# A change to a kernel

A Trainium2 kernel in Tile for eight cores. Each change is traced through the code before it is run; then its result is given, and at the end why.

## The inputs

From the reference program:

~~~python
kernel_name = 'mk_macaron_d1_jaxref_r8_32f7de'
~~~

The reference program's inputs, by name, type and shape, before any split over the cores:

~~~text
L0_attn_x: bfloat16 [8, 512, 128]
L0_attn_q_w: bfloat16 [128, 128]
L0_attn_q_b: bfloat16 [128]
L0_attn_kv_w: bfloat16 [128, 256]
L0_attn_kv_b: bfloat16 [256]
L0_attn_o_w: bfloat16 [128, 128]
L0_attn_o_b: bfloat16 [128]
L0_ffn_ln_gamma: bfloat16 [128]
L0_ffn_ln_beta: bfloat16 [128]
L0_ffn_abel_w: bfloat16 [128, 128]
L0_ffn_abel_b: bfloat16 [128]
L0_ffn_moe_gate_w: bfloat16 [128, 8]
L0_ffn_moe_gate_b: bfloat16 [8]
L0_ffn_ew1: bfloat16 [8, 128, 256]
L0_ffn_eb1: bfloat16 [8, 256]
L0_ffn_ew2: bfloat16 [8, 256, 128]
L0_ffn_eb2: bfloat16 [8, 128]
L0_ffn_gens: bfloat16 [3, 128, 128]
L0_ffn_gc_w: bfloat16 [256, 1]
L0_ffn_gc_b: bfloat16 [1]
~~~

## The kernel

This version passes the check below.

~~~python
import heapq
import math
import ml_dtypes
import numpy as np
from concourse import bass, mybir
F32 = mybir.dt.float32
BF = mybir.dt.bfloat16
HF = mybir.dt.float16
AF = mybir.ActivationFunctionType
ALU = mybir.AluOpType
AX = mybir.AxisListType
P = 128
T = 512
NT = 4
NH = 16
HD = 8
E = 8
EPS = 1e-5
SQ = 4
_S177 = math.sqrt(177.0)
X3 = 2.0 / 3.0
X1 = X3 * (1 + _S177) / 88
X2 = X3 * (1 + _S177) / 352
X4 = (-271 + 29 * _S177) / (315 * X3)
X5 = 11 * (-1 + _S177) / (1260 * X3)
X6 = 11 * (-9 + _S177) / (5040 * X3)
X7 = (89 - _S177) / (5040 * X3 * X3)
Y2 = (857 - 58 * _S177) / 630
def input_shard_spec():
    return {"L0_attn_x": (("core_a", "core_b", "hbm"), None, None)}
class K:
    pass
def _consts():
    k = np.arange(P)
    ca = np.zeros((P, 2 * P), np.float16)
    ca[:, 0:P] = np.eye(P)
    ca[:, P:] = k[:, None] <= k[None, :]
    t = np.arange(T)
    cb = np.zeros((19, 3, 512), np.float32)
    cb[0:3, 0] = np.stack([np.ones(T), (t // 16) * 16, t % 16])
    for i in range(16):
        cb[3 + i, 0] = (t % 256) // 16 == i
    slope = np.arange(1, NH + 1) / NH
    cq = cb[:, 1].reshape(19, NH, 32)
    ck = cb[:, 2].reshape(19, NH, 32)
    cq[0, :, 10] = slope
    cq[0, :, 11] = slope
    cq[1, :, 8] = -1
    cq[2, :, 9] = -1
    ck[0, :, 8] = slope
    ck[0, :, 9] = slope
    ck[1, :, 10] = 1
    ck[2, :, 11] = 1
    for i in range(16):
        cq[3 + i, :, 12 + i] = 1
        ck[3 + i, :, 12:12 + i] = -30000.0
    return ca, cb.reshape(19, 1536).astype(np.float16)
def kernel(tc, ins, outs):
    with tc.sbuf_pool(name="w", bufs=1) as wp, tc.sbuf_pool(name="act", bufs=1) as ap, \
         tc.sbuf_pool(name="rot", bufs=2) as rp, tc.psum_pool(name="ps", bufs=1) as pp:
        _Kernel(tc, ins, outs, wp, ap, rp, pp).build()
class _Kernel:
    def __init__(self, tc, ins, outs, wp, ap, rp, pp):
        self.tc, self.nc, self.out = tc, tc.nc, outs[0]
        self.I = {k[3:]: v for k, v in ins.items()}
        self.wp, self.ap, self.rp, self.pp = wp, ap, rp, pp
        self.ev, self.parked, self.now = {}, {}, 0.0
    def m(self, shape, dt, name):
        return self.pp.tile(shape, dt, name=name, tag="m", bufs=4)
    def s(self, shape, dt, name):
        return self.pp.tile(shape, dt, name=name, tag="s", bufs=2)
    def fire(self, name):
        self.ev[name] = self.now
        for i, g in self.parked.pop(name, []):
            heapq.heappush(self.heap, (self.now, i, g))
    def run(self, stages):
        self.heap = [(t, i, g) for i, (t, g) in enumerate(stages)]
        heapq.heapify(self.heap)
        while self.heap:
            t, i, g = heapq.heappop(self.heap)
            self.now = t
            v = next(g, None)
            if v is None:
                continue
            if isinstance(v, str):
                if v in self.ev:
                    heapq.heappush(self.heap, (max(t, self.ev[v]), i, g))
                else:
                    self.parked.setdefault(v, []).append((i, g))
            else:
                heapq.heappush(self.heap, (t + v, i, g))
        assert not self.parked, list(self.parked)
    def gelu(self, **kw):
        self.nc.scalar.activation(func=AF.Gelu, **kw)
    def exp(self, **kw):
        self.nc.scalar.activation(func=AF.Exp, **kw)
    def loads(self):
        nc, I, wp = self.nc, self.I, self.wp
        row = lambda a: a.rearrange("(o p) -> o p", o=1)
        ca_np, cb_np = _consts()
        wt = lambda shape, name, dt=BF: wp.tile(shape, dt, name=name)
        self.x = x = self.ap.tile([P, 2, 2, P], BF, name="x")
        xr = I["attn_x"][0].rearrange("(h p t) c -> p h t c", h=2, t=2)
        ca = wt([P, 2 * P], "ca", HF)
        self.ew1, self.ew2 = ew1, ew2 = wt([P, E, 2 * P], "ew1"), wt([P, E, 2, P], "ew2")
        self.brow = brow = wt([1, 3 * P + 32], "brow")
        gw, gens = wt([P, E], "gw"), wt([P, 3, P], "gens")
        self.gcab, self.gcb = gcab, gcb = wt([P, P], "gcab"), wt([P, 1], "gcb")
        self.eb2, self.abw = eb2, abw = wt([E, P], "eb2"), wt([P, P], "abw")
        rows, erow = wt([4, P], "rows"), wt([E, P, 2], "erow")
        warm = wp.tile([P, 1], F32, name="warm")
        nc.vector.memset(warm[:], 0.0)
        nc.scalar.activation(out=warm[:], in_=warm[:], func=AF.Gelu)
        self.dum = wt([P, P], "dum")
        nc.vector.memset(self.dum[:], 0.0)
        self.ones = ones = wp.tile([1, P], BF, name="ones")
        nc.vector.memset(ones[:], 1.0)
        self.mhalf = wp.tile([P, NT], F32, name="mhalf")
        nc.vector.memset(self.mhalf[:], -0.5)
        idx = nc.vector.partition_id() % 3
        w1 = lambda a, b: nc.sync.dma_start(out=ew1[:, a:b], in_=I["ffn_ew1"][a:b].rearrange("e p h -> p e h"))
        w2 = lambda a, b: nc.sync.dma_start(out=ew2[:, a:b], in_=I["ffn_ew2"][a:b].rearrange("e (p c) d -> p e c d", c=2))
        nc.sync.dma_start(out=x[:, 0], in_=xr[:, 0])
        nc.sync.dma_start(out=ca[:], in_=nc.inline_tensor(ca_np, "ca_c")[:, :])
        nc.gpsimd.dma_start(out=rows[0:1, :], in_=row(I["ffn_ln_gamma"]))
        nc.gpsimd.dma_start(out=rows[1:2, :], in_=row(I["ffn_ln_beta"]))
        nc.gpsimd.dma_start(out=rows[2:4, :], in_=I["ffn_gc_w"].rearrange("(c p) o -> (c o) p", p=P))
        self.gbb = gbb = wt([P, E], "gbb")
        nc.gpsimd.dma_start(out=gbb[:], in_=row(I["ffn_moe_gate_b"]).broadcast_to([P, E]))
        nc.sync.dma_start(out=gens[:], in_=I["ffn_gens"].rearrange("n p c -> p n c"))
        nc.sync.dma_start(out=erow[:], in_=I["ffn_eb1"].rearrange("e (p c) -> e p c", c=2))
        w1(0, 2)
        nc.sync.dma_start(out=gw[:], in_=I["ffn_moe_gate_w"][:, :])
        nc.sync.dma_start(out=x[:, 1], in_=xr[:, 1])
        w2(0, 2)
        w1(2, 4)
        nc.sync.dma_start(out=eb2[:], in_=I["ffn_eb2"][:, :])
        w2(2, 4)
        w1(4, 8)
        w2(4, 8)
        sd = nc.sync.dma_start
        sd(out=abw[:], in_=I["ffn_abel_w"][:, :])
        sd(out=brow[:, 0:P], in_=row(I["ffn_abel_b"]))
        sd(out=gcab[:], in_=I["ffn_gc_w"][0:P].rearrange("p o -> o p").broadcast_to([P, P]))
        sd(out=gcb[:], in_=row(I["ffn_gc_b"]).broadcast_to([P, 1]))
        self.qw, self.kvw, self.ow = qw, kvw, ow = wt([P, P], "qw"), wt([P, 2 * P], "kvw"), wt([P, P], "ow")
        self.cb, self.qbr = cb, qbr = wt([19, 3, 512], "cb", HF), wt([1, 2, P], "qbr")
        sd(out=qw[:], in_=I["attn_q_w"][:, :])
        sd(out=kvw[:], in_=I["attn_kv_w"][:, :])
        sd(out=cb[:].rearrange("p a b -> p (a b)"), in_=nc.inline_tensor(cb_np, "cb_c")[:, :])
        sd(out=qbr[:, 0, :], in_=row(I["attn_q_b"]))
        sd(out=qbr[:, 1, :], in_=row(I["attn_kv_b"][0:P]))
        sd(out=brow[:, P + 32:2 * P + 32], in_=row(I["attn_kv_b"][P:2 * P]))
        sd(out=ow[:], in_=I["attn_o_w"][:, :])
        sd(out=brow[:, 2 * P + 32:3 * P + 32], in_=row(I["attn_o_b"]))
        self.identb = ca[:, 0:P]
        self.idx, self.gens = idx, gens
        self.ident = wp.tile([P, P], F32, name="ident")
        nc.gpsimd.tensor_copy(out=self.ident[:], in_=self.identb)
        self.cols = wp.tile([P, 20], F32, name="cols")
        self.gw32 = wp.tile([P, E], F32, name="gw32")
        self.tri = wp.tile([P, P], BF, name="tri")
        self.erow, self.rows, self.gw, self.ca = erow, rows, gw, ca
        self.Rb = wp.tile([P, P + 1], HF, name="Rb")
    def cols_stage(self):
        nc = self.nc
        yield 0.0
        ct = self.m([P, 20], F32, "ct")
        for c in range(2):
            nc.tensor.matmul(ct[:, 8 * c:8 * c + 8], lhsT=self.erow[:, :, c], rhs=self.identb[0:E, 0:E], start=True, stop=True)
        nc.tensor.matmul(ct[:, 16:20], lhsT=self.rows[:], rhs=self.identb[0:4, 0:4], start=True, stop=True)
        nc.scalar.copy(out=self.cols[:], in_=ct[:])
        nc.scalar.copy(out=self.gw32[:], in_=self.gw[:])
    def attn_consts(self):
        nc, wp = self.nc, self.wp
        yield 0.0
        nc.gpsimd.tensor_copy(out=self.tri[:], in_=self.ca[:, P:2 * P])
        sc = 1.0 / math.sqrt(HD)
        self.qwp = wp.tile([P, NH, 32], HF, name="qwp")
        self.kwp = wp.tile([P, NH, 32], HF, name="kwp")
        self.vaug = self.ap.tile([P, NT, NH, 16], HF, name="vaug")
        nc.gpsimd.memset(self.qwp[:], 0.0)
        nc.gpsimd.memset(self.kwp[:], 0.0)
        nc.gpsimd.memset(self.vaug[:], 1.0)
        hd = lambda a: a.rearrange("p (h d) -> p h d", d=HD)
        self.crhs = self.cb[:, 0, :]
        self.cq = self.cb[:, 1, :].rearrange("p (h d) -> p h d", d=32)
        self.ck = self.cb[:, 2, :].rearrange("p (h d) -> p h d", d=32)
        nc.gpsimd.tensor_scalar(out=self.qwp[:, :, 0:HD], in0=hd(self.qw[:]), scalar1=sc, scalar2=0.0, op0=ALU.mult, op1=ALU.add)
        nc.gpsimd.tensor_copy(out=self.kwp[:, :, 0:HD], in_=hd(self.kvw[:, 0:P]))
        nc.gpsimd.tensor_scalar(out=self.cq[0:1, :, 0:HD], in0=hd(self.qbr[:, 0, :]), scalar1=sc, scalar2=0.0, op0=ALU.mult, op1=ALU.add)
        nc.gpsimd.tensor_copy(out=self.ck[0:1, :, 0:HD], in_=hd(self.qbr[:, 1, :]))
    def expm(self):
        nc, wp, tc = self.nc, self.wp, self.tc
        yield 0.0
        g = wp.tile([P, 2, P], F32, name="g32")
        nc.vector.tensor_scalar(out=g[:, 0, :], in0=self.gens[:, bass.ds(self.idx, 1), :].rearrange("p o c -> p (o c)"),
                                scalar1=2.0 ** -SQ, scalar2=None, op0=ALU.mult)
        tp = self.m([P, P], F32, "ext")
        nc.tensor.transpose(tp[:], g[:, 0, :], self.ident[:])
        yield 0.3
        nc.scalar.copy(out=g[:, 1, :], in_=tp[:])
        def prod(l, r):
            ps = self.m([P, 2, P], F32, "exps")
            nc.tensor.matmul(ps[:, 0, :], lhsT=l[:, 1, :], rhs=r[:, 0, :], start=True, stop=True)
            nc.tensor.matmul(ps[:, 1, :], lhsT=r[:, 0, :], rhs=l[:, 1, :], start=True, stop=True)
            return ps
        t2 = lambda n: wp.tile([P, 2, P], F32, name=n)
        stt = nc.vector.scalar_tensor_tensor
        rA, tA = t2("ex_rA"), t2("ex_tA")
        u, a2, l, r, t0 = t2("ex_u"), t2("ex_a2"), t2("ex_l"), t2("ex_r"), t2("ex_t")
        yield 0.3
        a2p = prod(g, g)
        yield 0.7
        nc.scalar.copy(out=a2[:], in_=a2p[:])
        stt(out=u[:], in0=a2p[:], scalar=X2 / X1, in1=g[:], op0=ALU.mult, op1=ALU.add)
        i4 = wp.tile([P, P], F32, name="ex_i4")
        nc.gpsimd.tensor_scalar(out=i4[:], in0=self.ident[:], scalar1=X4, scalar2=0.0, op0=ALU.mult, op1=ALU.add)
        nc.gpsimd.tensor_scalar(out=rA[:], in0=g[:], scalar1=X5, scalar2=0.0, op0=ALU.mult, op1=ALU.add)
        for k in range(2):
            nc.gpsimd.tensor_tensor(out=rA[:, k, :], in0=rA[:, k, :], in1=i4[:], op=ALU.add)
        yield 0.5
        a4p = prod(a2, u)
        l0 = t2("ex_l0")
        nc.gpsimd.tensor_scalar(out=l0[:], in0=a2[:], scalar1=X3, scalar2=0.0, op0=ALU.mult, op1=ALU.add)
        stt(out=rA[:], in0=a2[:], scalar=X6, in1=rA[:], op0=ALU.mult, op1=ALU.add)
        yield 0.7
        stt(out=l[:], in0=a4p[:], scalar=X1, in1=l0[:], op0=ALU.mult, op1=ALU.add)
        stt(out=r[:], in0=a4p[:], scalar=X7 * X1, in1=rA[:], op0=ALU.mult, op1=ALU.add)
        for k in range(2):
            nc.gpsimd.tensor_tensor(out=tA[:, k, :], in0=g[:, k, :], in1=self.ident[:], op=ALU.add)
        yield 0.8
        a8p = prod(l, r)
        stt(out=tA[:], in0=a2[:], scalar=Y2, in1=tA[:], op0=ALU.mult, op1=ALU.add)
        yield 0.7
        nc.vector.tensor_tensor(out=t0[:], in0=a8p[:], in1=tA[:], op=ALU.add)
        cur = t0
        for s_ in range(SQ - 1):
            yield 0.4
            ps = prod(cur, cur)
            yield 0.6
            cur = t2("ex_s%d" % s_)
            nc.scalar.copy(out=cur[:, 0, :], in_=ps[:, 0, :])
            nc.vector.tensor_copy(out=cur[:, 1, :], in_=ps[:, 1, :])
        yield 0.4
        ps = prod(cur, cur)
        yield 0.6
        send = wp.tile([P, P], F32, name="ex_send")
        nc.vector.tensor_copy(out=send[:], in_=ps[:, bass.ds((2 - self.idx) // 2, 1), :].rearrange("p o c -> p (o c)"))
        yield 0.3
        allE = wp.tile([P, 8, P], F32, name="allE")
        with tc.collective(replica_groups=[list(range(8))], shared_outs=[allE[:]], sems=1) as cc:
            (recv,) = cc.sems
            cc.remote_dma_broadcast_einops(allE[:], send[:], remote_sem=recv, repeat="R p f -> S p R f")
            cc.wait_inc(recv, 16, acquire=[allE[:]])
        yield 4.4
        vps = self.m([P, P], F32, "vps")
        nc.tensor.matmul(vps[:], lhsT=allE[:, 1, :], rhs=allE[:, 0, :], start=True, stop=True)
        yield 0.5
        v = wp.tile([P, P], F32, name="ex_v")
        nc.vector.tensor_copy(out=v[:], in_=vps[:])
        yield 0.3
        rps = self.m([P, 2, P], F32, "rps")
        nc.tensor.matmul(rps[:, 1, :], lhsT=allE[:, 2, :], rhs=v[:], start=True, stop=True)
        nc.tensor.matmul(rps[:, 0, :], lhsT=v[:], rhs=allE[:, 2, :], start=True, stop=True)
        yield 0.5
        rT = wp.tile([P, P], F32, name="rT")
        nc.vector.tensor_copy(out=rT[:], in_=rps[:, 1, :])
        nc.scalar.copy(out=self.Rb[:, 0:P], in_=rps[:, 0, :])
        yield 0.3
        rg = self.m([P, 1], F32, "rg")
        nc.tensor.matmul(rg[:], lhsT=rT[:], rhs=self.cols[:, 19:20], start=True, stop=True)
        nc.vector.tensor_copy(out=self.Rb[:, P:P + 1], in_=rg[:])
        yield 0.4
        self.fire("R")
    def stats(self, xin):
        nc = self.nc
        mv = self.rp.tile([P, 2, 2], F32, name="mv", bufs=4)
        st = self.rp.tile([P, 2, 6], F32, name="st", bufs=3)
        for t in range(2):
            nc.vector.bn_stats(out=st[:, t, :], in_=xin[:, t, :])
        for t in range(2):
            nc.vector.bn_aggr(out=mv[:, t, :], in_=st[:, t, :])
        return mv
    def rsqrt_affine(self, mv, a, b, name):
        nc = self.nc
        v = self.rp.tile([P, 2], F32, name="v_" + name)
        r = self.rp.tile([P, 2], F32, name="r_" + name)
        nc.vector.tensor_scalar(out=v[:], in0=mv[:, :, 1], scalar1=a, scalar2=b, op0=ALU.mult, op1=ALU.add)
        nc.gpsimd.tensor_tensor(out=r[:], in0=v[:], in1=self.mhalf[:, 0:2], op=ALU.pow)
        return r
    def ffn_tiles(self, nt, n):
        ap = self.ap
        F = K()
        F.nt, F.n = nt, n
        F.xnT = ap.tile([P, nt, P], HF, name="xnT" + n)
        F.xnf = ap.tile([P, nt, P], F32, name="xnf" + n)
        F.w = ap.tile([P, nt, E], F32, name="wgt" + n)
        F.wb = ap.tile([P, nt, E], HF, name="wb" + n)
        F.base = ap.tile([P, nt, P], F32, name="base" + n)
        F.ab = ap.tile([P, nt, P], HF, name="ab" + n)
        F.agl = ap.tile([P, nt], F32, name="agl" + n)
        F.ms = ap.tile([P, nt, P], HF, name="ms" + n)
        F.mv = {}
        return F
    def ffn_norm(self, F, xin, t0, act, ev):
        nc, rp = self.nc, self.rp
        yield 0.0
        F.mv[t0] = mv = self.stats(xin)
        rr = self.rsqrt_affine(mv, 1.0 + EPS, EPS * EPS, "rr")
        yield 1.7
        z = rp.tile([P, 2, P], F32, name="zf")
        zt = self.m([P, 2, P], F32, "zt")
        for t in range(2):
            nc.vector.tensor_scalar(out=z[:, t, :], in0=xin[:, t, :], scalar1=mv[:, t, 0:1], scalar2=rr[:, t:t + 1],
                                    op0=ALU.subtract, op1=ALU.mult)
            nc.tensor.transpose(zt[:, t, :], z[:, t, :], self.ident[:])
        yield 0.9
        g, b = self.cols[:, 16:17], self.cols[:, 17:18]
        xnT, xnf = F.xnT[:, t0:t0 + 2], F.xnf[:, t0:t0 + 2]
        nc.vector.tensor_scalar(out=xnf, in0=zt[:], scalar1=g, scalar2=b, op0=ALU.mult, op1=ALU.add)
        if act:
            nc.scalar.activation(out=xnT, in_=zt[:], func=AF.Identity, scale=g, bias=b)
        else:
            nc.vector.tensor_scalar(out=xnT, in0=zt[:], scalar1=g, scalar2=b, op0=ALU.mult, op1=ALU.add)
        yield 0.5
        self.fire(ev)
    def ffn_base(self, F, xin, t0):
        nc, rp = self.nc, self.rp
        yield 0.0
        mv = F.mv[t0]
        r = self.rsqrt_affine(mv, 1.0, EPS, "r")
        ca = rp.tile([P, 2], F32, name="ca_")
        cb = rp.tile([P, 2], F32, name="cb_")
        nc.gpsimd.tensor_scalar(out=ca[:], in0=r[:], scalar1=0.5, scalar2=1.0, op0=ALU.mult, op1=ALU.add)
        nc.gpsimd.tensor_tensor(out=cb[:], in0=r[:], in1=mv[:, :, 0], op=ALU.mult)
        nc.gpsimd.tensor_scalar(out=cb[:], in0=cb[:], scalar1=-0.5, scalar2=0.0, op0=ALU.mult, op1=ALU.add)
        for t in range(2):
            yield 1.0
            nc.gpsimd.tensor_scalar(out=F.base[:, t0 + t, :], in0=xin[:, t, :], scalar1=ca[:, t:t + 1], scalar2=cb[:, t:t + 1],
                                    op0=ALU.mult, op1=ALU.add)
    def ffn_gate(self, F, evs, done):
        nc, rp, nt = self.nc, self.rp, F.nt
        yield 0.0
        lg = self.m([P, nt, E], F32, "lg")
        for h in range(nt // 2):
            yield evs[h]
            for t in range(2 * h, 2 * h + 2):
                nc.tensor.matmul(lg[:, t, :], lhsT=F.xnf[:, t, :], rhs=self.gw32[:], start=True, stop=True)
        yield 0.4
        l = rp.tile([P, nt, E], F32, name="l%d" % nt)
        nc.vector.tensor_tensor(out=l[:], in0=lg[:], in1=self.gbb[:].unsqueeze(1).to_broadcast([P, nt, E]), op=ALU.add)
        m8 = rp.tile([P, nt, 8], F32, name="m8%d" % nt)
        for t in range(nt):
            nc.vector.max(out=m8[:, t, :], in_=l[:, t, :])
        th = rp.tile([P, nt], F32, name="th%d" % nt)
        w2 = rp.tile([P, nt], F32, name="w2%d" % nt)
        nc.vector.tensor_tensor(out=th[:], in0=m8[:, :, 0], in1=m8[:, :, 1], op=ALU.subtract)
        nc.scalar.activation(out=th[:], in_=th[:], func=AF.Tanh, scale=0.5)
        yield 0.6
        w = F.w
        wa = rp.tile([P, nt, E], F32, name="wa%d" % nt)
        bc = lambda a: a.to_broadcast([P, nt, E])
        tt = nc.vector.tensor_tensor
        tt(out=wa[:], in0=l[:], in1=bc(m8[:, :, 0:1]), op=ALU.is_ge)
        tt(out=w[:], in0=l[:], in1=bc(m8[:, :, 1:2]), op=ALU.is_ge)
        nc.vector.tensor_scalar(out=w2[:], in0=th[:], scalar1=-0.5, scalar2=0.5, op0=ALU.mult, op1=ALU.add)
        tt(out=wa[:], in0=wa[:], in1=bc(th[:].unsqueeze(2)), op=ALU.mult)
        tt(out=w[:], in0=w[:], in1=bc(w2[:].unsqueeze(2)), op=ALU.mult)
        tt(out=w[:], in0=w[:], in1=wa[:], op=ALU.add)
        nc.vector.tensor_copy(out=F.wb[:], in_=w[:])
        yield 0.8
        self.fire(done)
    def ffn_experts(self, F, start, after, gate, done):
        nc, rp, nt = self.nc, self.rp, F.nt
        K_ = 4 // nt
        W = nt * P
        yield start
        if after:
            yield after
        xn = F.xnT[:].rearrange("p t c -> p (t c)")
        hs, ps = [], []
        def hid(u):
            hp = self.s([P, K_, 2, W], F32, "hp")
            h = rp.tile([P, K_, 2, W], HF, name="h", bufs=3)
            for k in range(K_):
                e = K_ * u + k
                for c in range(2):
                    nc.tensor.matmul(hp[:, k, c, :], lhsT=self.ew1[:, e, :].rearrange("p (j c) -> p c j", c=2)[:, c, :], rhs=xn,
                                     start=True, stop=True)
            for k in range(K_):
                e = K_ * u + k
                for c in range(2):
                    self.gelu(out=h[:, k, c, :], in_=hp[:, k, c, :], bias=self.cols[:, 8 * c + e:8 * c + e + 1])
            hs.append(h)
        def proj(u):
            eo = self.m([P, K_, nt, P], F32, "eo")
            for k in range(K_):
                for t in range(nt):
                    for c in range(2):
                        nc.tensor.matmul(eo[:, k, t, :], lhsT=hs[u][:, k, c, t * P:(t + 1) * P], rhs=self.ew2[:, K_ * u + k, c, :],
                                         start=(c == 0), stop=(c == 1))
            p = rp.tile([P, K_, nt, P], HF, name="p", bufs=3)
            wv = F.w[:, :, K_ * u:K_ * u + K_].rearrange("p t e -> p e t").unsqueeze(3).to_broadcast([P, K_, nt, P])
            nc.vector.tensor_tensor(out=p[:], in0=eo[:], in1=wv, op=ALU.mult)
            ps.append(p)
        def fold(u):
            for k in range(K_):
                for t in range(nt):
                    nc.tensor.matmul(mt[:, t, :], lhsT=ps[u][:, k, t, :], rhs=self.identb, start=False,
                                     stop=(u == U - 1 and k == K_ - 1 and t == nt - 1))
        U = E // K_
        dt = 1.2 if nt == 4 else 1.5
        hid(0)
        yield 0.3
        hid(1)
        yield gate
        wt = self.m([E, nt, P], HF, "wt")
        for t in range(nt):
            nc.tensor.transpose(wt[:, t, :], F.wb[:, t, :], self.identb)
        wT = rp.tile([E, nt, P], HF, name="wT%d" % nt)
        nc.vector.tensor_copy(out=wT[:], in_=wt[:])
        mt = self.m([P, nt, P], F32, "mt")
        yield dt - 0.3
        for u in range(U):
            if u + 2 < U:
                hid(u + 2)
            else:
                if u + 2 == U:
                    abp = self.s([P, nt, P], F32, "abp")
                    for t in range(nt):
                        nc.tensor.matmul(abp[:, t, :], lhsT=F.xnT[:, t, :], rhs=self.abw[:], start=True, stop=False)
                        nc.tensor.matmul(abp[:, t, :], lhsT=self.ones[:], rhs=self.brow[:, 0:P], start=False, stop=True)
                    self.gelu(out=F.ab[:], in_=abp[:])
                    tmp = rp.tile([P, nt, P], F32, name="tmp%d" % nt, bufs=1)
                    nc.gpsimd.tensor_tensor(out=tmp[:], in0=F.ab[:], in1=self.gcab[:].unsqueeze(1).to_broadcast([P, nt, P]), op=ALU.mult)
            proj(u)
            if u == 0:
                nc.tensor.matmul(mt[:].rearrange("p t c -> p (t c)"), lhsT=self.eb2[:], rhs=wT[:].rearrange("p t c -> p (t c)"),
                                 start=True, stop=False)
            else:
                fold(u - 1)
            yield dt
        self.fire(done)
        fold(U - 1)
        for h in range(nt // 2):
            nc.vector.tensor_copy(out=F.ms[:, 2 * h:2 * h + 2], in_=mt[:, 2 * h:2 * h + 2])
        nc.vector.tensor_reduce(out=F.agl[:], in_=tmp[:], axis=AX.X, op=ALU.add)
        nc.vector.tensor_scalar(out=F.agl[:], in0=F.agl[:], scalar1=self.gcb[:], scalar2=None, op0=ALU.add)
        yield 0.6
        self.fire("ms" + F.n)
    def ffn_tail(self, F, t0, xout, ev, done):
        nc, rp = self.nc, self.rp
        for e in ev:
            yield e
        mo = self.m([P, 2, P + 1], F32, "mo")
        for t in range(2):
            nc.tensor.matmul(mo[:, t, :], lhsT=F.ms[:, t0 + t, :], rhs=self.Rb[:], start=True, stop=True)
        yield 0.4
        gl = rp.tile([P, 2], F32, name="gl")
        gm = rp.tile([P, 2], F32, name="gm")
        ga = rp.tile([P, 2], F32, name="ga")
        nc.vector.tensor_tensor(out=gl[:], in0=mo[:, :, P], in1=F.agl[:, t0:t0 + 2], op=ALU.add)
        nc.scalar.activation(out=gl[:], in_=gl[:], func=AF.Tanh, scale=0.5)
        yield 0.5
        nc.vector.tensor_scalar(out=ga[:], in0=gl[:], scalar1=-0.25, scalar2=0.25, op0=ALU.mult, op1=ALU.add)
        nc.vector.tensor_scalar(out=gm[:], in0=gl[:], scalar1=0.25, scalar2=0.25, op0=ALU.mult, op1=ALU.add)
        for t in range(2):
            base = F.base[:, t0 + t, :]
            nc.vector.scalar_tensor_tensor(out=base, in0=F.ab[:, t0 + t, :], scalar=ga[:, t:t + 1], in1=base,
                                           op0=ALU.mult, op1=ALU.add)
            nc.vector.scalar_tensor_tensor(out=xout[:, t, :], in0=mo[:, t, 0:P], scalar=gm[:, t:t + 1], in1=base,
                                           op0=ALU.mult, op1=ALU.add)
        yield 1.3
        self.fire(done)
    def attn_pre(self, xin, hf, ev, act):
        nc, rp, ap = self.nc, self.rp, self.ap
        yield ev
        mv = self.stats(xin)
        r = self.rsqrt_affine(mv, 1.0, EPS, "ra")
        yield 1.7
        z = rp.tile([P, 2, P], HF, name="za")
        zt = self.m([P, 2, P], HF, "zta")
        for t in range(2):
            nc.vector.tensor_scalar(out=z[:, t, :], in0=xin[:, t, :], scalar1=mv[:, t, 0:1], scalar2=r[:, t:t + 1],
                                    op0=ALU.subtract, op1=ALU.mult)
            nc.tensor.transpose(zt[:, t, :], z[:, t, :], self.identb)
        xT = rp.tile([P, 2 * P], HF, name="xT")
        nc.vector.tensor_copy(out=xT[:].rearrange("c (p t) -> c t p", t=2), in_=zt[:])
        yield 1.2
        ts = slice(hf * 256, hf * 256 + 256)
        for g in range(4):
            qk = self.m([P, 2, 256], F32, "qk")
            for i, (w_, c_) in enumerate(((self.qwp, self.cq), (self.kwp, self.ck))):
                nc.tensor.matmul(qk[:, i, :], lhsT=c_[:, 4 * g:4 * g + 4, :].rearrange("p a b -> p (a b)"), rhs=self.crhs[:, ts], start=True, stop=False)
                nc.tensor.matmul(qk[:, i, :], lhsT=w_[:, 4 * g:4 * g + 4, :].rearrange("p a b -> p (a b)"), rhs=xT[:], start=False, stop=True)
            qkt = ap.tile([P, 2, 256], HF, name="qkt%d_%d" % (g, hf))
            if g % 2 == 1 and act:
                nc.scalar.copy(out=qkt[:], in_=qk[:])
            else:
                nc.vector.tensor_copy(out=qkt[:], in_=qk[:])
            self.qk[hf].append(qkt)
            if g == 0:
                vp = self.m([P, 2, P], F32, "vp")
                for t in range(2):
                    nc.tensor.matmul(vp[:, t, :], lhsT=xT[:, t * P:(t + 1) * P], rhs=self.kvw[:, P:2 * P], start=True, stop=False)
                    nc.tensor.matmul(vp[:, t, :], lhsT=self.ones[:], rhs=self.brow[:, P + 32:2 * P + 32], start=False, stop=True)
                nc.vector.tensor_copy(out=self.vaug[:, 2 * hf:2 * hf + 2, :, 0:HD], in_=vp[:].rearrange("p t (h d) -> p t h d", d=HD))
            self.fire("qk%d_%d" % (g, hf))
            yield 0.7
    def attn_core(self, hf, after, done):
        nc, rp = self.nc, self.rp
        if after:
            yield after
        yp = self.m([P, NH, 2, 16], F32, "yp")
        chunks = [(hp, kh) for hp in range(NH // 2) for kh in range(hf + 1)]
        loc, mask = {}, []
        def tri():
            d = mask.pop()[:].rearrange("p j (k q) -> p j k q", k=2)[:, :, :, 0:P]
            nc.vector.tensor_tensor(out=d, in0=d, in1=self.tri[:].unsqueeze(1).unsqueeze(1).to_broadcast([P, 2, 2, P]), op=ALU.mult)
        def pv(hp):
            for jj in range(2):
                h = 2 * hp + jj
                for qi in range(2):
                    last = 2 * hf + qi
                    for i in range(last + 1):
                        tl, off = loc[hp, i]
                        o = off + qi * P
                        nc.tensor.matmul(yp[:, h, qi, 0:9], lhsT=tl[:, jj, o:o + P], rhs=self.vaug[:, i, h, 0:9],
                                         start=(i == 0), stop=(i == last))
        for n, (hp, kh) in enumerate(chunks):
            g, j0 = hp // 2, 2 * (hp % 2)
            diag = kh == hf
            K_ = 28 if diag else 12
            w = 384 if diag else 512
            yield "qk%d_%d" % (g, hf)
            sp = self.s([P, 2, T], F32, "sp")
            pt = rp.tile([P, 2, T], BF, name="pt", bufs=8)
            for kk in range(2):
                q0 = P * kk if diag else 0
                for jj in range(2):
                    r = 32 * (j0 + jj)
                    nc.tensor.matmul(sp[:, jj, 256 * kk:256 * kk + 256 - q0], lhsT=self.qk[kh][g][r:r + K_, 1, kk * P:(kk + 1) * P],
                                     rhs=self.qk[hf][g][r:r + K_, 0, q0:256], start=True, stop=True)
                loc[hp, 2 * kh + kk] = (pt, 256 * kk - q0)
            self.exp(out=pt[:, :, 0:w], in_=sp[:, :, 0:w])
            if mask:
                tri()
            if diag:
                mask.append(pt)
            if n >= 2 and chunks[n - 2][0] != chunks[n - 1][0]:
                pv(chunks[n - 2][0])
            yield 0.8 if diag else 1.0
        self.fire(done)
        tri()
        for hp in range(NH // 2 - (2 if hf == 0 else 1), NH // 2):
            pv(hp)
        self.yp[hf] = yp
        yield 0.5
        self.fire("y%d" % hf)
    def attn_post(self, hf, xin, xout, done):
        nc, rp = self.nc, self.rp
        yield "y%d" % hf
        yp = self.yp[hf]
        rs = rp.tile([P, NH, 2], F32, name="rs")
        yield 0.4
        nc.vector.reciprocal(out=rs[:], in_=yp[:, :, :, 8])
        yn = rp.tile([P, 2, NH, HD], HF, name="yn")
        yt = self.m([P, 2, P], HF, "yt")
        for t in range(2):
            nc.vector.tensor_tensor(out=yn[:, t], in0=yp[:, :, t, 0:HD], in1=rs[:, :, t:t + 1].to_broadcast([P, NH, HD]), op=ALU.mult)
            nc.tensor.transpose(yt[:, t, :], yn[:, t].rearrange("p h d -> p (h d)"), self.identb)
        yT = rp.tile([P, 2 * P], HF, name="yT")
        nc.vector.tensor_copy(out=yT[:], in_=yt[:].rearrange("p t c -> p (t c)"))
        op_ = self.m([P, 2, P], F32, "op_")
        yv = yT[:].rearrange("c (p t) -> c t p", t=2)
        for t in range(2):
            nc.tensor.matmul(op_[:, t, :], lhsT=yv[:, t, :], rhs=self.ow[:], start=True, stop=False)
            nc.tensor.matmul(op_[:, t, :], lhsT=self.ones[:], rhs=self.brow[:, 2 * P + 32:3 * P + 32], start=False, stop=True)
        nc.vector.tensor_tensor(out=xout, in0=op_[:], in1=xin, op=ALU.add)
        yield 3.2
        self.fire(done)
    def gather(self, xo, hf, ev):
        nc, tc = self.nc, self.tc
        yield ev
        yield 0.0
        every = self.ap.tile([P, 8, 2 * P], BF, name="every%d" % hf)
        with tc.collective(replica_groups=[list(range(8))], shared_outs=[every[:]], sems=1) as cc:
            (recv,) = cc.sems
            cc.remote_dma_broadcast_einops(every[:], xo[:].rearrange("p t c -> p (t c)"), remote_sem=recv, repeat="R p f -> S p R f")
            cc.wait_inc(recv, 16, acquire=[every[:]])
        o = self.out[:, hf * 256:hf * 256 + 256, :].rearrange("r (p t) c -> p r (t c)", t=2)
        for q in range(2):
            nc.sync.dma_start(out=o[:, 4 * q:4 * q + 4], in_=every[:, 4 * q:4 * q + 4])
    def build(self):
        with self.tc.manual_schedule():
            self.plan()
    def chain(self, *gens):
        for g in gens:
            yield from g
    def when(self, ev, g):
        yield ev
        yield from g
    def dummy(self, n):
        yield 0.0
        d = self.m([P, P], F32, "dump")
        for _ in range(n):
            self.nc.tensor.matmul(d[:], lhsT=self.dum[:], rhs=self.dum[:], start=True, stop=True)
    def plan(self):
        ap = self.ap
        self.qk, self.yp = [[], []], {}
        self.loads()
        x0 = self.x
        x1 = [ap.tile([P, 2, P], F32, name="x1_%d" % h) for h in range(2)]
        x2 = [ap.tile([P, 2, P], F32, name="x2_%d" % h) for h in range(2)]
        xo = [ap.tile([P, 2, P], BF, name="xo_%d" % h) for h in range(2)]
        F, GA, GB = self.ffn_tiles(4, "F"), self.ffn_tiles(2, "A"), self.ffn_tiles(2, "B")
        G = (GA, GB)
        st = [(3.6, self.cols_stage()), (3.35, self.expm())]
        st += [(2.9 + 0.4 * h, self.ffn_norm(F, x0[:, h], 2 * h, True, "nF%d" % h)) for h in range(2)]
        st += [(7.5 + 2.5 * h, self.ffn_base(F, x0[:, h], 2 * h)) for h in range(2)]
        st += [(4.0, self.ffn_gate(F, ["nF0", "nF1"], "gF")), (13.0, self.attn_consts()),
               (5.0, self.ffn_experts(F, "nF1", None, "gF", "eF"))]
        for h in range(2):
            st += [(0.0, self.ffn_tail(F, 2 * h, x1[h], ["R", "msF"] if h == 0 else ["x1_0"], "x1_%d" % h)),
                   (0.0, self.attn_pre(x1[h], h, "x1_%d" % h, h == 0)),
                   (0.0, self.attn_core(h, None if h == 0 else "c0", "c%d" % h)),
                   (0.0, self.attn_post(h, x1[h][:], x2[h][:], "x2_%d" % h)),
                   (0.0, self.when("x2_%d" % h, self.ffn_norm(G[h], x2[h], 0, False, "nG%d" % h))),
                   (0.0, self.when("nG%d" % h, self.ffn_base(G[h], x2[h], 0))),
                   (0.0, self.when("x2_%d" % h, self.ffn_gate(G[h], ["nG%d" % h], "gG%d" % h))),
                   (0.0, self.ffn_experts(G[h], "nG%d" % h, "c1" if h == 0 else "eG0", "gG%d" % h, "eG%d" % h)),
                   (0.0, self.ffn_tail(G[h], 0, xo[h], ["ms" + "AB"[h]], "xo%d" % h)),
                   (0.0, self.gather(xo[h], h, "xo%d" % h))]
        st += [(0.2 + 0.3 * i, self.dummy(3)) for i in range(10)] + [(3.4 + 0.5 * i, self.dummy(2)) for i in range(10)]
        self.run(st)
~~~

## The check

Each version is built for the chip and then run in the instruction-level simulator with its race detector on. The run must end, and the outputs must be finite and agree with the reference within bounds. A version can fail by a data race, a semaphore race, a deadlock, NaN or inf, wrong values, a read of memory that it has not written, or a refusal by the build. The simulator fills memory that was never written with NaN and refuses most reads of bytes that still belong to an earlier tile. Tile gives a tile its slot at its first write; tiles of one tag take their slots in the order in which the code first writes them, while other ready work may be reordered; a deadlock over slots is found when the kernel is built.

## Change 1, to the kernel above

~~~diff
--- before.py
+++ after.py
@@ -121,17 +121,17 @@
         w1 = lambda a, b: nc.sync.dma_start(out=ew1[:, a:b], in_=I["ffn_ew1"][a:b].rearrange("e p h -> p e h"))
         w2 = lambda a, b: nc.sync.dma_start(out=ew2[:, a:b], in_=I["ffn_ew2"][a:b].rearrange("e (p c) d -> p e c d", c=2))
         nc.sync.dma_start(out=x[:, 0], in_=xr[:, 0])
+        nc.sync.dma_start(out=gens[:], in_=I["ffn_gens"].rearrange("n p c -> p n c"))
+        nc.sync.dma_start(out=x[:, 1], in_=xr[:, 1])
         nc.sync.dma_start(out=ca[:], in_=nc.inline_tensor(ca_np, "ca_c")[:, :])
         nc.gpsimd.dma_start(out=rows[0:1, :], in_=row(I["ffn_ln_gamma"]))
         nc.gpsimd.dma_start(out=rows[1:2, :], in_=row(I["ffn_ln_beta"]))
         nc.gpsimd.dma_start(out=rows[2:4, :], in_=I["ffn_gc_w"].rearrange("(c p) o -> (c o) p", p=P))
         self.gbb = gbb = wt([P, E], "gbb")
         nc.gpsimd.dma_start(out=gbb[:], in_=row(I["ffn_moe_gate_b"]).broadcast_to([P, E]))
-        nc.sync.dma_start(out=gens[:], in_=I["ffn_gens"].rearrange("n p c -> p n c"))
         nc.sync.dma_start(out=erow[:], in_=I["ffn_eb1"].rearrange("e (p c) -> e p c", c=2))
         w1(0, 2)
         nc.sync.dma_start(out=gw[:], in_=I["ffn_moe_gate_w"][:, :])
-        nc.sync.dma_start(out=x[:, 1], in_=xr[:, 1])
         w2(0, 2)
         w1(2, 4)
         nc.sync.dma_start(out=eb2[:], in_=I["ffn_eb2"][:, :])
@@ -308,7 +308,7 @@
         yield 0.0
         F.mv[t0] = mv = self.stats(xin)
         rr = self.rsqrt_affine(mv, 1.0 + EPS, EPS * EPS, "rr")
-        yield 1.7
+        yield 1.6
         z = rp.tile([P, 2, P], F32, name="zf")
         zt = self.m([P, 2, P], F32, "zt")
         for t in range(2):
@@ -616,8 +616,8 @@
         xo = [ap.tile([P, 2, P], BF, name="xo_%d" % h) for h in range(2)]
         F, GA, GB = self.ffn_tiles(4, "F"), self.ffn_tiles(2, "A"), self.ffn_tiles(2, "B")
         G = (GA, GB)
-        st = [(3.6, self.cols_stage()), (3.35, self.expm())]
-        st += [(2.9 + 0.4 * h, self.ffn_norm(F, x0[:, h], 2 * h, True, "nF%d" % h)) for h in range(2)]
+        st = [(5.0, self.cols_stage()), (3.2, self.expm())]
+        st += [(2.4 + 0.85 * h, self.ffn_norm(F, x0[:, h], 2 * h, True, "nF%d" % h)) for h in range(2)]
         st += [(7.5 + 2.5 * h, self.ffn_base(F, x0[:, h], 2 * h)) for h in range(2)]
         st += [(4.0, self.ffn_gate(F, ["nF0", "nF1"], "gF")), (13.0, self.attn_consts()),
                (5.0, self.ffn_experts(F, "nF1", None, "gF", "eF"))]
@@ -632,5 +632,5 @@
                    (0.0, self.ffn_experts(G[h], "nG%d" % h, "c1" if h == 0 else "eG0", "gG%d" % h, "eG%d" % h)),
                    (0.0, self.ffn_tail(G[h], 0, xo[h], ["ms" + "AB"[h]], "xo%d" % h)),
                    (0.0, self.gather(xo[h], h, "xo%d" % h))]
-        st += [(0.2 + 0.3 * i, self.dummy(3)) for i in range(10)] + [(3.4 + 0.5 * i, self.dummy(2)) for i in range(10)]
+        st += [(0.2, self.dummy(32))] + [(3.5 + 0.5 * i, self.dummy(4)) for i in range(10)]
         self.run(st)
~~~

### Trace

1. The diff, hunk by hunk.
 - `loads`: the DMAs of `gens` and `x[:, 1]` move ahead of `ca` on the sync queue. Tiles, shapes and sources are unchanged.
 - `ffn_norm`: the first non-zero yield goes from 1.7 to 1.6. This is a virtual time in the heap of `run`.
 - `plan`: `cols_stage` goes from 3.6 to 5.0 and `expm` from 3.35 to 3.2; `ffn_norm` starts go from 2.9 and 3.3 to 2.4 and 3.25. They touch `cols`, `gw32`, `g32` and tag "m".
 - `plan`, last line: ten `dummy(3)` become one `dummy(32)` at 0.2; ten `dummy(2)` from 3.4 become ten `dummy(4)` from 3.5. They touch tag "m" and `dum`.

2. The DMA moves. Could a consumer now be traced before its load? `self.loads()` runs whole before `self.run(st)`, so every load is emitted ahead of any stage. The three moved lines name the tiles created above them: `x` from the `ap` pool, `gens` and `ca` by `wt`. Destinations are disjoint: `x[:, 0]` and `x[:, 1]` are different halves. The Trainium skill says two DMAs on one queue are not ordered at completion, so consumers need a semaphore wait; Tile makes that from the recorded write. This hunk closes.

3. The dummies. `d = self.m([P, P], F32, "dump")` takes 512 bytes per partition, one bank slot of tag "m". 32 matmuls write the same 128 columns, each with `start=True, stop=True`, operands both `dum`, which `nc.vector.memset(self.dum[:], 0.0)` fills in `loads`. Nothing reads `d`, so its slot is released after its last matmul. The first trip, at 0.2, now takes one "m" tile rather than ten; the last of the later group is at 3.5 + 4.5 = 8.0. No value flows out. Closes.

4. `expm` at 3.2. It reads `gens` and `ident`, both written in `loads`, and emits `g` and the transpose at 3.2, the copy at 3.5. The read of `self.cols[:, 19:20]` comes after `yield 4.4` and many more, well past 5.0. Closes.

5. The order of emission is what `run` makes: it pops the smallest time, and a number adds to it. Does every reader of `cols` still come after its writer? The only writer is `nc.scalar.copy(out=self.cols[:], in_=ct[:])` in `cols_stage`, which starts at 5.0, yields 0.0, and emits at 5.0. `loads` only creates the tile: `self.cols = wp.tile([P, 20], F32, name="cols")`, with no memset.

6. `ffn_norm` for h = 0, by hand. Pop at 2.4, `yield 0.0`, pop again at 2.4: `stats` and `rsqrt_affine`. `yield 1.6` gives 4.0: `z` and the transposes into `zt`. `yield 0.9` gives 4.9: `g, b = self.cols[:, 16:17], self.cols[:, 17:18]`, followed by `nc.vector.tensor_scalar(out=xnf, in0=zt[:], scalar1=g, scalar2=b, ...)` and the `AF.Identity` activation. 4.9 lies below 5.0, so these instructions are emitted before the copy that fills `cols`. Earlier times were 2.9 + 1.7 + 0.9 = 5.5 against 3.6, safely later.

7. Could something still order that read after the write? No event guards it: between 2.4 and 4.9 the generator yields only numbers. The stages are created under `manual_schedule`, and Tile's dependency is drawn from accesses already traced, so a later write becomes a write-after-read behind the reader, not its source. Nor does any other statement write columns 16 and 17 under another name. The operand is a [P, 1] pointer scalar from SBUF bytes that nobody has written.

8. Remaining readers. h = 1 reads at 3.25 + 1.6 + 0.9 = 5.75, after 5.0. `ffn_gate` starts its matmuls with `gw32` once "nF0" fires at 4.9 + 0.5 = 5.4, after `gw32` is written at 5.0. `hid` waits for "nF1" at 6.25 and reads `cols` afterwards. Only the h = 0 reads are early. `ct` in tag "m" itself follows other tiles in emission order and its copy is emitted with it, so no slot cycle appears here.

9. Weighing. The early read of `cols` in step 6 is fixed by constant times and happens on every schedule. It is met before any NaN in an output or wrong value could matter, because the tile has had no first write, hence no written bytes (and no slot) when it is read. The forecast is a failure by a read of memory that was never written, reported either when the kernel is built or at that instruction in the simulator.

Verdict before the run: it reads memory that it has not written, or goes out of bounds (chance of passing: 3 in 100).

### Result

The version read memory that it had not written, or went out of bounds.

~~~text
concourse.bass_interp.WorkerFailure: Worker process crashed during simulation: 1 (exit code 1), 2 (exit code 1), 3 (exit code 1), 4 (exit code 1), 5 (exit code 1), 6 (exit code 1), 7 (exit code 1), 8 (exit code 1)
Worker 1 raised RuntimeError: Attempt to read data for sbuf tensor cols_169 (id: 30) accessed memory that's uninitialized
(The other workers' errors are in this exception's `raised`, and on stderr.)
~~~

## Trying a fix

Steps 5 to 7 found this fault. The tensor `cols_169` of the message is the tile `cols`. The start 5.0 of `cols_stage` puts its only write behind the read at 4.9 in `ffn_norm` for h = 0; a start of 4.8 keeps the delay and restores the order.

~~~diff
--- before.py
+++ after.py
@@ -617,5 +617,5 @@
         F, GA, GB = self.ffn_tiles(4, "F"), self.ffn_tiles(2, "A"), self.ffn_tiles(2, "B")
         G = (GA, GB)
-        st = [(5.0, self.cols_stage()), (3.2, self.expm())]
+        st = [(4.8, self.cols_stage()), (3.2, self.expm())]
         st += [(2.4 + 0.85 * h, self.ffn_norm(F, x0[:, h], 2 * h, True, "nF%d" % h)) for h in range(2)]
         st += [(7.5 + 2.5 * h, self.ffn_base(F, x0[:, h], 2 * h)) for h in range(2)]
~~~

At 4.8 the copy into `cols` is emitted before the first reader at 4.9; `gw32` is also filled before the gate at 5.4. The later start than the former 3.6 stays. The new risk is tag "m": `ct` now comes while `zt` of h = 0 is live, but `a2p` was last read at 4.5 and each dummy tile has no reader. At most four tiles overlap near 5.5, where `lg`, `zt` and `a4p` meet a dummy, so a slot deadlock is unlikely. Chance of passing: 94 in 100.

The patched version passed the check.

The run confirms that a start of 4.8 cures the fault in the simulator; the patched version was not run on a chip. The patch adds no wait beyond the real dependency. It gives up 0.2 of the delay of `cols_stage` and leaves a margin of 0.1 in schedule time. The printed code shows no second reader to mend. The moved loads and the regrouped dummies passed together, so no run tested either alone.

## Why change 1 failed

The deciding rule is the code's emission order together with Tile's tracking of accesses already traced: a read gets a producer only from a write traced before it. Before the change, the start times and yields alone protected these lines: 3.6 for the write against 2.9 + 1.7 + 0.9 = 5.5 for the read. The later write and the earlier read had to come together: a write at 5.0 is still ahead of a read at 5.5, and a write at 3.6 is ahead of a read at 4.9.

A chip would likely compute wrong values: for h = 0 the code scales and shifts `xnT` and `xnf` with whatever SBUF held (not run).

The trace in hindsight. Steps 5 and 6 decided it. Step 9 left two places open, "reported either when the kernel is built or at that instruction in the simulator"; the second held: the build went through, and the simulator raised the error. Step 2 miscounts "The three moved lines": two DMAs move, those of `gens` and `x[:, 1]`, and the line of `ca` stays; its conclusion does not depend on the count. Recounted, 5.75, 5.4 and 6.25 in step 8 hold, as do 5.5 and 3.6 in step 6. The result settles step 7's doubt: nothing else filled or ordered those columns before the read. Steps 2 to 4, on the moved loads, the dummies and the `expm` start, are borne out for the simulator by the patched version, which keeps all of them.

To carry over. When start times or yields of stages in a time-ordered emission list change, recompute the emission time of every unguarded reader against that of the writer whose value it needs; the start times and yields may be the only thing that puts the producer first.
